# A change to a kernel

A Trainium2 kernel in raw Bass. Each change is traced through the code before it is run; then its result is given, and at the end why.

## The inputs

From the reference program:

~~~python
kernel_name = 'mk_hybrid_d2_jaxref_r8_68a1e7'
~~~

The reference program's inputs, by name, type and shape:

~~~text
L0_attn_a_x: float32 [2, 512, 256]
L0_attn_a_Wq: float32 [256, 2048]
L0_attn_a_Wk: float32 [256, 2048]
L0_attn_a_Wv: float32 [256, 2048]
L0_attn_a_Wo: float32 [2048, 256]
L0_attn_a_betas: float32 [1, 16, 1, 128]
L0_attn_b_Wq: float32 [256, 2048]
L0_attn_b_bq: float32 [2048]
L0_attn_b_Wk: float32 [256, 2048]
L0_attn_b_bk: float32 [2048]
L0_attn_b_Wv: float32 [256, 2048]
L0_attn_b_bv: float32 [2048]
L0_attn_b_Wo: float32 [2048, 256]
L0_attn_b_bo: float32 [256]
L0_ffn_gate_w: float32 [8, 256]
L0_ffn_shared_gate_w: float32 [1, 256]
L0_ffn_shared_gate_up_w: float32 [1408, 256]
L0_ffn_shared_down_w: float32 [256, 704]
L0_ffn_w13: float32 [8, 352, 256]
L0_ffn_w2: float32 [8, 256, 176]
L1_attn_a_Wq: float32 [256, 256]
L1_attn_a_bq: float32 [256]
L1_attn_a_Wk: float32 [64, 256]
L1_attn_a_bk: float32 [64]
L1_attn_a_Wv: float32 [64, 256]
L1_attn_a_bv: float32 [64]
L1_attn_a_Wo: float32 [256, 256]
L1_attn_a_bo: float32 [256]
L1_attn_b_Wq: float32 [256, 256]
L1_attn_b_Wk: float32 [256, 64]
L1_attn_b_Wv: float32 [256, 64]
L1_attn_b_Wout: float32 [256, 256]
L1_ffn_gate_w: float32 [8, 256]
L1_ffn_w1: float32 [8, 256, 352]
L1_ffn_w2: float32 [8, 176, 256]
L1_ffn_sw1: float32 [176, 256]
L1_ffn_sw2: float32 [176, 256]
L1_ffn_sw3: float32 [256, 176]
~~~

## The kernel

This version passes the check below. Parts that the changes do not touch are left out, as marked.

~~~python
from contextlib import ExitStack
import concourse.bass as bass
from concourse import mybir
ALU = mybir.AluOpType
ACT = mybir.ActivationFunctionType
AX = mybir.AxisListType
F32 = mybir.dt.float32
F32R = mybir.dt.float32r
BF16 = mybir.dt.bfloat16
U32 = mybir.dt.uint32
I32 = mybir.dt.int32
P = 128
B, S, D = 2, 512, 256
TOK = B * S
NT = TOK // P
TB = S // P
DC = D // P
HALF = 512
# ... lines 19 to 21 left out
N_EXP, TOP_K, INTER = 8, 2, 176
# ... lines 23 to 27 left out
SH_COLS = SH_DOWN + D
EXP_DOWN = 2 * DC * INTER
EXP_COLS = EXP_DOWN + 2 * D
ROWS = TOP_K * NT
XG_RING, Y_RING = 12, 8
E_PART = EXP_COLS // 2
# ... lines 34 to 40 left out
def f32(ap):
    return ap.bitcast(F32)
def spread(ap, n):
    return ap.unsqueeze(len(ap.shape)).broadcast_to([*ap.shape, n])
# ... lines 45 to 48 left out
        self.engine, self.sem, self.n = engine, sem, 0
# ... lines 50 to 53 left out
def product(pe, out, stationary, moving, first, last):
    (sh, sl), (mh, ml) = stationary, moving
    pe.matmul(out, sh, mh, start=first, stop=False, skip_group_check=True)
    pe.matmul(out, sh, ml, start=False, stop=False, skip_group_check=True)
    return pe.matmul(out, sl, mh, start=False, stop=last, skip_group_check=True)
# ... lines 59 to 77 left out
        self.res = res
# ... lines 79 to 96 left out
        at = slice(half * TB, (half + 1) * TB)
# ... lines 98 to 105 left out
class Norm:
    def __init__(self, nc, ctx, sem, name, res, banks, xn=None, by_segment=False, measured="",
                 by_run=False):
        sb = lambda what, shape: ctx.enter_context(nc.sbuf_tensor(f"{name}_{what}", shape, F32))
        self.res, self.banks, self.by_segment, self.measured, self.by_run = res, banks, by_segment, measured, by_run
        self.xn = sb("xn", [P, NT, D]) if xn is None else xn
        self.of = Moments(sem, "ln", res)
# ... lines 113 to 124 left out
        x, res = self.res.x, self.res
# ... lines 126 to 144 left out
    def turn(self, pe, k, j, tile, c):
        rows = self.xn[:, tile, c * P:(c + 1) * P]
        if self.by_run:
            to = self.banks[k].rearrange("p (m g n) -> p g m n", g=GROUPS, n=RUN)[:, j, :, :]
            return pe.matmul(to, rows, self.res.by_token[:].rearrange("p (m n) -> p m n", n=RUN), start=True, stop=True,
                             skip_group_check=True)
# ... lines 151 to 161 left out
        self.of.root(pool, 1, ready=self.measured in ("moments", "both"))
# ... lines 163 to 179 left out
def ffn_stage(nc, name, res, shared, experts, gate_w, routing, scratch, owner_is_gated, renormalise, measured, out, held_hi=None):
# ... lines 181 to 184 left out
    with ExitStack() as ctx:
        sem = ctx.enter_context(Semaphores(nc, name))
        sb = lambda what, shape, dt=F32: ctx.enter_context(nc.sbuf_tensor(f"{name}_{what}", shape, dt))
        def first_of(what, shape):
            with nc.sbuf_tensor(f"{name}_{what}", shape, F32) as first:
                return first
        banks = [ctx.enter_context(nc.psum_tensor(f"{name}_bank{i}", [P, HALF], F32)) for i in range(8)]
# ... lines 192 to 194 left out
        norm = Norm(nc, ctx, sem, f"{name}_ln", res, [b[:] for b in banks[4:8]], measured=measured)
# ... lines 196 to 198 left out
        w_hi, w_lo = sb("w_hi", [P, held, SH_COLS], F32R), sb("w_lo", [P, held, SH_COLS], F32R)
# ... lines 200 to 221 left out
        probs, row_sum = sb("probs", [P, NT, N_EXP]), sb("row_sum", [P, NT])
# ... lines 223 to 228 left out
        before = sb("before", [P, 2, N_EXP, N_EXP])
        base, upto = sb("base", [P, N_EXP]), sb("upto", [P, N_EXP])
        slot, mine = sb("slot", [P, NT, N_EXP]), sb("mine", [P, TOP_K, NT, N_EXP])
# ... lines 232 to 283 left out
        def _(sp):
# ... lines 285 to 298 left out
            rows = y_rows[0:ROWS * P, :].rearrange("(k t p) d -> p k t d", k=TOP_K, p=P)
# ... lines 300 to 534 left out
        def _(act):
# ... lines 536 to 596 left out
            def x_out(i):
# ... lines 598 to 600 left out
                act.activation(xe_hi[:, i % 2, :], xt_bank[i % 2][:, 0:D], ACT.Copy).then_inc(xe_hi_done, 1)
# ... lines 602 to 606 left out
            def h_out(i):
# ... lines 608 to 610 left out
                act.activation(he_hi[0:IHALF, i % 2, :], ht_bank[i % 2][0:IHALF, 0:D], ACT.Copy).then_inc(he_hi_done, 1)
            def y_out(i):
# ... lines 613 to 615 left out
                act.activation(y[:, i % Y_RING, :], y_bank[i % 2][:, 0:D], ACT.Copy).then_inc(y_done, 1)
# ... lines 617 to 636 left out
        def _(dve):
            then = Chain(dve, step)
            def low(n):
                hi, lo = halves(n)
                dve.wait_ge(raw_hi_done, n + 1)
                dve.tensor_tensor(lo, raw[:, n % 3, :], f32(hi), ALU.subtract).then_inc(raw_lo_done, 1)
            def h_of(n, half):
# ... lines 644 to 650 left out
                dve.tensor_tensor(h_of_chunk(n)[k, half, :], up_rows[k, :], silu_of_chunk(n)[k, half, :], ALU.mult).then_inc(h_done, 1)
            def h_low(n, half):
# ... lines 653 to 656 left out
                dve.tensor_tensor(h_lo[k, n % 2, at], h_of_chunk(n)[k, half, :], f32(h_hi[k, n % 2, at]),
                                  ALU.subtract).then_inc(h_lo_done, 1)
# ... lines 659 to 661 left out
            dve.tensor_tensor(gate_lo[:], gate_raw[:], f32(gate_hi[:]), ALU.subtract).then_inc(gate_split, 1)
# ... lines 663 to 682 left out
            dve.tensor_tensor(shifted[:], logits[:, :, 0:N_EXP], top8[:, :, 0:1].broadcast_to([P, NT, N_EXP]),
                              ALU.subtract).then_inc(shifted_done, 1)
# ... lines 685 to 701 left out
            dve.tensor_tensor(tile_hit[:, :, 2, :], tile_iota.unsqueeze(1).broadcast_to([P, ROWS, TILES]),
                              spread(in_tile[:], TILES), ALU.is_equal).then_inc(tile_hit_done, 1)
# ... lines 704 to 713 left out
            dve.scalar_tensor_tensor(spare[:], found[:, 2, :], 1.0, spare_row, ALU.subtract, ALU.mult).then_inc(spare_done, 1)
# ... lines 715 to 758 left out
            def add_tiles(n):
# ... lines 760 to 762 left out
                for k in range(by_vector):
                    for t in (2 * n, 2 * n + 1):
                        if k:
                            dve.wait_ge(y_added, 2 * by_vector * n + 2 * (k - 1) + t % 2 + 1)
                        dve.scalar_tensor_tensor(res.x[:, t, :], yg[:, k, t, :], token_w[:, t, k:k + 1], res.x[:, t, :],
                                                 ALU.mult, ALU.add).then_inc(y_added, 1)
# ... lines 769 to 780 left out
            def choose():
                for k in range(TOP_K):
                    last = dve.tensor_tensor(mine[:, k, :, :], hit[:, k, :, :], probs[:], ALU.mult)
                then(last)
                then(dve.tensor_reduce(chosen[:].rearrange("p t k -> p k t"), mine[:], AX.X, ALU.add))
            def weigh():
                if renormalise:
# ... lines 788 to 790 left out
                    then(dve.tensor_tensor(token_w[:], chosen[:], spread(row_sum[:], TOP_K), ALU.mult))
                else:
                    then(dve.tensor_copy(token_w[:], chosen[:]))
            def diagonal(half):
                some = slice(half * TB, (half + 1) * TB)
                dve.tensor_tensor(weight_diagonal[:, some, :], res.ident[:].unsqueeze(1).broadcast_to([P, TB, P]), spread(token_w[:, some, 1], P),
                                  ALU.mult).then_inc(diagonal_done, 1)
# ... lines 798 to 805 left out
            def h_of_tile(i):
# ... lines 807 to 809 left out
                dve.tensor_tensor(h_e[:, i % 2, :], u_bank[i % 2][:, INTER:2 * INTER], silu_e[:, i % 2, :],
                                  ALU.mult).then_inc(h_e_done, 1)
            def low_x(i):
                dve.wait_ge(xe_hi_done, i + 1)
                dve.tensor_tensor(xe_lo[:, i % 2, :], xt_bank[i % 2][:, 0:D], f32(xe_hi[:, i % 2, :]), ALU.subtract).then_inc(xe_lo_done, 1)
            def low_h(i):
                dve.wait_ge(he_hi_done, i + 1)
                dve.tensor_tensor(he_lo[0:IHALF, i % 2, :], ht_bank[i % 2][0:IHALF, 0:D], f32(he_hi[0:IHALF, i % 2, :]),
                                  ALU.subtract).then_inc(he_lo_done, 1)
# ... lines 819 to 870 left out
HEADS, DH = 16, 128
GROUP = 4
GROUPS = HEADS // GROUP
WIDE = GROUP * DH
UNIT_OF_ROW = (0, 0, 1, 2)
UNIT_ROWS = ((0, 1), (2,), (3,))
ROW_AT = (0, P, 0, 0)
def wide_stage(nc, name, res, t, by_run):
    scale = 1.0 / DH ** 0.5
    with ExitStack() as ctx:
        sem = ctx.enter_context(Semaphores(nc, name))
        sb = lambda what, shape, dt=F32: ctx.enter_context(nc.sbuf_tensor(f"{name}_{what}", shape, dt))
        banks = [ctx.enter_context(nc.psum_tensor(f"{name}_bank{i}", [P, HALF], F32)) for i in range(8)]
        acc, s_bank, t_bank, o_bank, fill_bank = banks[:2], banks[2:4], banks[4:6], banks[6], banks[7]
# ... lines 885 to 905 stand in the diff
        w_loaded = [sem(f"w_loaded{p}") for p in "kvo"]
        w_hi_done = sem("w_hi_done")
        w_split = [sem(f"w_split{p}") for p in "kvo"]
        bias_loaded, bk_loaded, bv_loaded, bq_scaled = sem("bias_loaded"), sem("bk_loaded"), sem("bv_loaded"), sem("bq_scaled")
        k_ready, v_ready, q_ready = sem("k_ready"), sem("v_ready"), sem("q_ready")
        k_done, v_done, q_done = sem("k_done"), sem("v_done"), sem("q_done")
        scores_ready, max_done, exp_done, inverse_done, probs_done = (
            sem("scores_ready"), sem("max_done"), sem("exp_done"), sem("inverse_done"), sem("probs_done"))
# ... lines 914 to 919 stand in the diff
        group_w = (t["wb_k"], t["wb_v"], t["wb_o"])
        Q_FILLS = 8
        K_FILLS, V_FILLS = [("k", f) for f in range(4)], [("v", f) for f in range(4)]
        Q_ALL = [("q", f) for f in range(Q_FILLS)]
        FILLS_OF = (Q_ALL + K_FILLS + V_FILLS, K_FILLS + V_FILLS)
        FIRST_FILLS = K_FILLS + Q_ALL
        first_values = (fill_bank, o_bank, *t_bank)
        def score_bank(h, r):
            return s_bank[(3 * h + UNIT_OF_ROW[r]) % 2][:, ROW_AT[r]:ROW_AT[r] + (r + 1) * P]
        def turned_bank(h, u):
            return t_bank[(3 * h + u) % 2]
# ... lines 931 to 936 left out
        def fills_of_step(i, b, h, more):
# ... lines 938 to 941 left out
            mine = [(i + b, 1 - b, kind, f) for kind, f in fills[n * h:n * (h + 1)]]
            return [[one] for one in mine] if n == 4 else [[mine[0]], [], [mine[1]], []]
        sem.clear_past()
        block = ctx.enter_context(nc.Block())
# ... lines 946 to 962 stand in the diff
                sp.dma_start(bq[:], t["bb_q"]).then_inc(bias_loaded, 16)
            load(0, load_queries)
            sp.dma_start(bo[:], t["bb_o"].partition_broadcast(P)).then_inc(bias_loaded, 16)
# ... lines 966 to 984 left out
        def _(pool):
            norm.gpsimd(pool)
            def split(i, some):
                for p in some:
# ... lines 989 to 1004 stand in the diff
            pool.wait_ge(bias_loaded, 32)
            if by_run:
# ... lines 1007 to 1023 stand in the diff
            keep_busy(pe, res, acc[0][:], 7)
            norm.tensor(pe)
            keep_busy(pe, res, acc[0][:], 7)
            pe.wait_ge(norm.lo_done, norm.ready(1 if by_run else 0))
            def weights(p, c, at, n):
                w = slice(c * WIDE + at, c * WIDE + at + n)
                return w_hi[:, p, w], w_lo[:, p, w]
            def fill(i, b, kind, f, bank):
                both = lambda c, at: (res.xh[:, c, at], res.xl[:, c, at])
                if kind == "k":
                    if f == 0:
                        pe.wait_ge(w_split[0], i + 1)
                    for c in range(DC):
                        last = product(pe, bank[:], weights(0, c, f * DH, DH), both(c, slice(b * S, (b + 1) * S)),
                                       c == 0, c == DC - 1)
                    last.then_inc(k_ready, 1)
                if kind == "q":
                    for j in range(2):
                        sub = slice((2 * f + j) * DH, (2 * f + j + 1) * DH)
                        for c in range(DC):
                            both_batches = tuple(x[:, c, :].rearrange("p (b n) -> p b n", b=B)[:, :, bass.ds(i * P, P)]
                                                 for x in (res.xh, res.xl))
                            last = product(pe, bank[:, j * B * P:(j + 1) * B * P], (wq_hi[:, c, sub], wq_lo[:, c, sub]),
                                           both_batches, j == 0 and c == 0, c == DC - 1)
                    last.then_inc(q_ready, 1)
                if kind == "v":
                    if f == 0:
                        pe.wait_ge(w_split[1], i + 1)
                    for c in range(DC):
                        last = product(pe, bank[:], both(c, slice(b * S + f * P, b * S + (f + 1) * P)),
                                       weights(1, c, 0, WIDE), c == 0, c == DC - 1)
                    last.then_inc(v_ready, 1)
            def next_fills(fills):
# ... lines 1057 to 1065 stand in the diff
                        read, n = v_done, 4 * U
                    pe.wait_ge(read, n)
                    fill(i, b, kind, f, fill_bank)
            def scores(b, h, n, u):
                if u == 2:
# ... lines 1071 to 1078 stand in the diff
            def turn(h, n, u):
                if u == 2:
                    pe.wait_ge(probs_t_done, 3 * n + 1)
                for r in UNIT_ROWS[u]:
# ... lines 1083 to 1089 stand in the diff
                for j in range(TB):
                    last = pe.matmul(o_bank[:, j * P:S], v[:, b, j, h * DH:(h + 1) * DH], probs_t[:, j, j * P:S],
                                     start=j == 0, stop=j == TB - 1, skip_group_check=True)
                last.then_inc(o_ready, 1)
            def project_out(h, n):
                pe.wait_ge(o_lo_done, n + 1)
                for j in range(TB):
                    at = slice(j * P, (j + 1) * P)
                    last = product(pe, acc[j // 2][:, j % 2 * D:(j % 2 + 1) * D], (o_hi[:, at], o_lo[:, at]),
                                   (w_hi[:, 2, h * D:(h + 1) * D], w_lo[:, 2, h * D:(h + 1) * D]), h == 0 and j % 2 == 0,
                                   h == GROUP - 1)
                last.then_inc(out_done, 1)
            def unit(i, b, more):
                U = B * i + b
                for h in range(GROUP):
                    n = GROUP * U + h
                    head_after = (b, h + 1, n + 1) if h + 1 < GROUP else (1 - b, 0, n + 1)
                    follows = more or h + 1 < GROUP
                    fills = fills_of_step(i, b, h, more)
                    if h and not more:
                        keep_busy(pe, res, fill_bank[:], 4)
# ... lines 1111 to 1117 stand in the diff
                    else:
                        keep_busy(pe, res, fill_bank[:], 8)
                    turn(h, n, 2)
                    if follows:
# ... lines 1122 to 1124 left out
                    if h == 0:
                        pe.wait_ge(v_done, TB * U + TB)
# ... lines 1127 to 1133 left out
                    if h == 0:
                        pe.wait_ge(acc_read, signals(2 * U))
                        pe.wait_ge(w_split[2], i + 1)
                    if not follows:
                        keep_busy(pe, res, fill_bank[:], 4)
# ... lines 1139 to 1145 stand in the diff
                if kind == "q" and f in (0, Q_FILLS // 2):
                    pe.wait_ge(wq_split, 1 if f == 0 else 2)
                if g >= 4:
                    pe.wait_ge(evacuated[FIRST_FILLS[g - 4][0]], FIRST_FILLS[g - 4][1] + 1)
                fill(0, 0, kind, f, ring[g % 4])
            for f in (0, 1):
                fill(0, 0, "v", f, first_values[f])
            pe.wait_ge(q_done, Q_FILLS)
# ... lines 1154 to 1158 left out
            pe.wait_ge(v_done, TB)
            keep_busy(pe, res, o_bank[:], 5)
            units(pe, unit)
            keep_busy(pe, res, fill_bank[:], 9)
        @block.scalar
# ... lines 1164 to 1170 stand in the diff
            act.activation(w_hi[:, 0, :], w_raw[:, 0, :], ACT.Copy).then_inc(k_hi_done, 1)
            norm.high_part(act, 2)
            norm.high_part(act, 3)
# ... lines 1174 to 1184 stand in the diff
                act.wait_ge(turned, 3 * n + u + 1)
                for r in UNIT_ROWS[u]:
                    from_ = turned_bank(h, u)[:, ROW_AT[r]:ROW_AT[r] + (r + 1) * P].rearrange("p (j q) -> p j q", q=P)
                    last = act.activation(probs_t[:, 0:r + 1, r * P:(r + 1) * P], from_, ACT.Copy)
                last.then_inc(probs_t_done, 1)
            def unit(i, b, more):
                U = B * i + b
                for h in range(GROUP):
# ... lines 1193 to 1195 left out
                    def next_fills(fills):
                        for i1, b1, kind, f in fills:
                            if kind == "k":
# ... lines 1199 to 1204 stand in the diff
                        exponentials(*after, 0)
                    turned_back(h, n, 2)
                    if follows:
# ... lines 1208 to 1210 left out
                    act.activation(o_hi[:], o_bank[:], ACT.Copy).then_inc(o_hi_done, 1)
# ... lines 1212 to 1214 left out
                    next_fills(fills[2] + fills[3])
            act.wait_ge(bk_loaded, 16)
            for f in range(GROUP):
# ... lines 1218 to 1223 stand in the diff
                exponentials(0, 0, u)
            units(act, unit)
        @block.vector
        def _(dve):
# ... lines 1228 to 1231 left out
            norm.low_part(dve, 0)
            norm.low_part(dve, 1)
            dve.wait_ge(k_hi_done, 1)
# ... lines 1235 to 1244 stand in the diff
            def evacuated(i, b, kind, f, bank):
# ... lines 1246 to 1257 stand in the diff
                    dve.wait_ge(v_ready, TB * (B * i + b) + f + 1)
                    dve.tensor_tensor(v[:, b, f, :], bank[:], bv[:], ALU.add).then_inc(v_done, 1)
            def row_max(h, n, u):
                dve.wait_ge(scores_ready, 3 * n + u + 1)
                for r in UNIT_ROWS[u]:
                    dve.tensor_reduce(neg_max[:, 4 * h + r:4 * h + r + 1], score_bank(h, r), AX.X, ALU.max,
                                      negate=True).then_inc(max_done, 1)
            def normalise(h, n, u):
                for r in UNIT_ROWS[u]:
                    one = row_sum[:, 4 * h + r:4 * h + r + 1]
# ... lines 1268 to 1274 stand in the diff
                for t in range(half * TB, (half + 1) * TB):
# ... lines 1276 to 1281 stand in the diff
                    dve.tensor_tensor(two, acc[a][:].rearrange("p (t d) -> p t d", d=D), two, ALU.add).then_inc(acc_read, 1)
            def unit(i, b, more):
                U = B * i + b
                for h in range(GROUP):
# ... lines 1286 to 1288 left out
                    def next_fills(fills):
                        for one in fills:
                            evacuated(*one, fill_bank)
# ... lines 1292 to 1298 left out
                    dve.tensor_tensor(o_lo[:], o_bank[:], f32(o_hi[:]), ALU.subtract).then_inc(o_lo_done, 1)
# ... lines 1300 to 1302 left out
                        normalise(*after, 2)
                    next_fills(fills[2] + fills[3])
                    if not more and h == 1:
# ... lines 1306 to 1312 stand in the diff
                row_max(0, 0, u)
            for f in (2, 3):
                evacuated(0, 0, "v", f, first_values[f])
            for u in (0, 1):
# ... lines 1317 to 1323 stand in the diff
PER_KV = Q_HEADS // KV_HEADS
SLOT = P // KV_HEADS
GQ_COLS = DC * P + D
GK_COLS = 2 * DC * P
WHOLE = 2 * P
def causal_gqa_stage(nc, name, res, t, held_hi):
    RING = 4
    with ExitStack() as ctx:
        sem = ctx.enter_context(Semaphores(nc, name))
        sb = lambda what, shape, dt=F32: ctx.enter_context(nc.sbuf_tensor(f"{name}_{what}", shape, dt))
        pairs = [ctx.enter_context(nc.psum_tensor(f"{name}_pair{i}", [P, 2, HALF], F32)) for i in range(RING)]
        norm = Norm(nc, ctx, sem, f"{name}_ln", res, [pairs[k // 2][:, k % 2, :] for k in range(NHALF * DC)], measured="first")
# ... lines 1336 to 1338 left out
        w_raw = sb("w_raw", [P, PER_KV, GQ_COLS])
        w_hi, w_lo = sb("w_hi", [P, PER_KV, GQ_COLS], F32R), sb("w_lo", [P, PER_KV, GQ_COLS], F32R)
        turn_q, turn_k = sb("turn_q", [P, S]), sb("turn_k", [P, S])
        columns, bv = sb("columns", [P, PER_KV + 4]), sb("bv", [P, P])
        bq, bk = columns[:, 0:PER_KV], columns[:, PER_KV:PER_KV + 1]
        low_rows, high_rows, shift_rows = (columns[:, PER_KV + 1 + n:PER_KV + 2 + n] for n in range(3))
        ident, pick = sb("ident_r", [P, P], F32R), sb("pick", [P, P], F32R)
        k = sb("k", [P, TOK])
        k_hi, k_lo, k_shift = (sb(what, [P, TOK], F32R) for what in ("k_hi", "k_lo", "k_shift"))
        v = sb("v", [P, NT, P])
        q, q_hi = sb("q", [P, S]), sb("q_hi", [P, S], F32R)
# ... lines 1350 to 1357 left out
        kv_hi_done, kv_split, wq_hi_done, wq_split, wo_hi_done, wo_split = (
            sem("kv_hi_done"), sem("kv_split"), sem("wq_hi_done"), sem("wq_split"), sem("wo_hi_done"), sem("wo_split"))
        shift_cleared, picks_made = sem("shift_cleared"), sem("picks_made")
        k_ready, k_rotated, k_hi_done, k_lo_done, k_shift_done = (
            sem("k_ready"), sem("k_rotated"), sem("k_hi_done"), sem("k_lo_done"), sem("k_shift_done"))
        v_ready, v_done = sem("v_ready"), sem("v_done")
        q_ready, q_rotated, q_hi_done, q_split = sem("q_ready"), sem("q_rotated"), sem("q_hi_done"), sem("q_split")
# ... lines 1365 to 1380 left out
        def ring_order():
            both = lambda kind, U, n, some=(0, 1): [(kind, U, n, h) for h in some]
            order = [("norm", 0), ("norm", 1), ("keys", 0), ("q", 0), ("values", 0)]
# ... lines 1384 to 1405 left out
        ring = ring_order()
        place = {step: n for n, step in enumerate(ring)}
# ... lines 1408 to 1415 left out
        def read(step):
# ... lines 1417 to 1419 left out
            if kind == "keys":
                return k_rotated, B
            if kind == "values":
                return v_done, at[0] + 1
# ... lines 1424 to 1433 left out
        def _(sp):
            sp.dma_start(kv_raw[:], t["wc_kv"]).then_inc(kv_loaded, 16)
            whole = t["wc_q"].rearrange("c p n -> p c n")
            sp.dma_start(w_raw[:, :, wq], whole[:, :, wq]).then_inc(wq_loaded, 16)
# ... lines 1438 to 1440 left out
            sp.dma_start(w_raw[:, :, wo], whole[:, :, wo]).then_inc(wo_loaded, 16)
            for one in range(N_EXP):
                sp.dma_start(f32(held_hi[:, one, :]), t["experts1_parts"][0][one]).then_inc(held_loaded, 16)
            sp.wait_ge(held_loaded, 16 * N_EXP)
        @block.gpsimd
        def _(pool):
            norm.gpsimd(pool)
            pool.wait_ge(norm.normed, NT)
            pool.wait_ge(wq_hi_done, 1)
            for c in range(PER_KV):
                pool.tensor_tensor(w_lo[:, c, wq], w_raw[:, c, wq], f32(w_hi[:, c, wq]), ALU.subtract).then_inc(wq_split, 1)
            pool.memset(f32(shift[:]), 0.0).then_inc(shift_cleared, 1)
            pool.wait_ge(wo_hi_done, 1)
            pool.tensor_tensor(w_lo[:, :, wo], w_raw[:, :, wo], f32(w_hi[:, :, wo]), ALU.subtract).then_inc(wo_split, 1)
            following.root(pool, 0)
        @block.tensor
        def _(pe):
# ... lines 1458 to 1460 left out
            def take(*step):
                if place[step] >= RING:
                    pe.wait_ge(*read(ring[place[step] - RING]))
                return held(*step)
            def keys(b):
# ... lines 1466 to 1480 left out
            def project_q(U):
                b, c = divmod(U, PER_KV)
                pe.wait_ge(wq_split, c + 1)
# ... lines 1484 to 1487 left out
                last.then_inc(q_ready, 1)
            def natural(U, r):
                to = [take("natural", U, r, h) for h in range(2)]
                b = U // PER_KV
                if r == 3:
                    pe.wait_ge(q_split, U + 1)
                    pe.wait_ge(k_lo_done, b + 1)
# ... lines 1495 to 1499 left out
                for g in range(KV_HEADS):
                    last = pe.matmul(to[g // 2][:, g % 2, r * P:n], res.ident_bf[:], res.causal[:], start=False, stop=True,
                                     skip_group_check=True)
                    if g % 2:
                        last.then_inc(nat_ready, 1)
            def shift_queries(U):
# ... lines 1506 to 1511 left out
                for r in range(TB):
                    last = pe.matmul(to[:, r * P:(r + 1) * P], shift[:, r, :], ident[:], start=False, stop=True,
                                     skip_group_check=True)
                last.then_inc(shift_ready, 1)
            def scores_of(U, j, g, part, to):
# ... lines 1517 to 1519 left out
                pe.matmul(to[:, g % 2, 0:n], k_part[slot(g), at], q_part[slot(g), :], start=part == 0, stop=False,
                          skip_group_check=True)
# ... lines 1522 to 1527 left out
            def step(U, x):
# ... lines 1529 to 1533 left out
                if x == 0:
                    pe.wait_ge(q_split, V + 1)
                    pe.wait_ge(k_lo_done, b + 1)
                queries_shifted(U, j)
                for part in range(2):
                    for g in range(KV_HEADS):
                        if g // 2 == p:
                            pe.matmul(for_max[:, g % 2, 0:n], q_both[slot(g), V % 3, r * P:n],
                                      (k_hi, k_lo)[part][slot(g), b * S:b * S + n], start=part == 0, stop=False,
                                      skip_group_check=True)
                        else:
                            scores_of(U, j, g, part, for_exp)
                for g in (2 * p, 2 * p + 1):
                    last = pe.matmul(for_max[:, g % 2, r * P:n], res.ident_bf[:], res.causal[:], start=False, stop=True,
                                     skip_group_check=True)
# ... lines 1549 to 1562 left out
            def attend(U, j):
                b = U // PER_KV
                pe.wait_ge(exp_done, scores_count(U, j, 0))
                if j == 0:
                    take("att", U)
                    pe.wait_ge(v_done, b + 1)
# ... lines 1569 to 1705 left out
        def _(dve):
# ... lines 1707 to 1713 left out
                dve.scalar_tensor_tensor(k[:, batch(b)], held("keys", 0)[:, b, :], bk, turn_k[:],
                                         ALU.add, ALU.mult).then_inc(k_rotated, 1)
# ... lines 1716 to 1723 left out
            def add_ones(b):
                dve.wait_ge(v_ready, b + 1)
                from_ = held("values", b)[:].rearrange("p a (t n) -> p (a t) n", n=WHOLE)[:, :, 0:P]
# ... lines 1727 to 1770 left out
            def add_to_stream(n):
                b = OUTS[n][0] // PER_KV
                mine = res.x[:, b * TB:(b + 1) * TB, :]
# ... lines 1774 to 1842 left out
def rms_gqa_stage(nc, name, res, t):
    with ExitStack() as ctx:
        sem = ctx.enter_context(Semaphores(nc, name))
        sb = lambda what, shape, dt=F32: ctx.enter_context(nc.sbuf_tensor(f"{name}_{what}", shape, dt))
        banks = [ctx.enter_context(nc.psum_tensor(f"{name}_bank{i}", [P, HALF], F32)) for i in range(8)]
        acc, s_bank, o_banks, sum_bank = banks[:2], banks[2:6], banks[6:8], banks[7]
        norm = Norm(nc, ctx, sem, f"{name}_ln", res, [b[:] for b in s_bank], measured="first")
# ... lines 1850 to 1853 left out
        w_raw = sb("w_raw", [P, PER_KV, GQ_COLS])
        w_hi, w_lo = sb("w_hi", [P, PER_KV, GQ_COLS], F32R), sb("w_lo", [P, PER_KV, GQ_COLS], F32R)
# ... lines 1856 to 1865 left out
        k_hi, k_lo = sb("k_hi", [P, TOK], F32R), sb("k_lo", [P, TOK], F32R)
        q_hi, q_both = sb("q_hi", [P, S], F32R), sb("q_both", [P, 2, S], F32R)
# ... lines 1868 to 1874 left out
        kv_loaded, w_loaded, loaded = sem("kv_loaded"), sem("w_loaded"), sem("loaded")
        kv_hi_done, kv_split, wq_hi_done, wq_split, wo_hi_done, wo_split = (
# ... lines 1877 to 1880 left out
        v_ready, v_done, sums_read, rms_step, rms_done = (
# ... lines 1882 to 1884 left out
        k_hi_done, k_lo_done, q_hi_done, q_split = sem("k_hi_done"), sem("k_lo_done"), sem("q_hi_done"), sem("q_split")
# ... lines 1886 to 1898 left out
        def ring(m):
# ... lines 1900 to 1954 left out
        def _(pe):
# ... lines 1956 to 2024 left out
            def scores(s, h):
# ... lines 2026 to 2029 left out
                keys = slice(b * S + j * P, b * S + (j + 1) * P)
# ... lines 2031 to 2100 left out
        def _(act):
# ... lines 2102 to 2128 left out
            for s in range(TB * UNITS):
# ... lines 2130 to 2135 left out
                for g in range(KV_HEADS):
                    act.wait_ge(scores_ready, 4 * s + g + 1)
                    act.activation(exps[:, s % 2, g, :], s_bank[g][:], ACT.Exp,
                                   scale=rms[:, b, 1, j:j + 1]).then_inc(exp_done, 1)
# ... lines 2140 to 2272 left out
SEG = 64
PAIRS = S // (2 * SEG)
SEGS = S // SEG
# ... lines 2276 to 2279 left out
SLOTS = 3 + HEADS // GROUP
def recurrent_stage(nc, name, res, t):
    scale = 1.0 / DH ** 0.5
    with ExitStack() as ctx:
        sem = ctx.enter_context(Semaphores(nc, name))
        sb = lambda what, shape, dt=F32: ctx.enter_context(nc.sbuf_tensor(f"{name}_{what}", shape, dt))
        def first_of(what, shape):
            with nc.sbuf_tensor(f"{name}_{what}", shape, F32) as first:
# ... lines 2288 to 2293 left out
        norm = Norm(nc, ctx, sem, f"{name}_ln", res, [w[:] for w in work],
                    flat[:, (SEGS + 1) * WIDE - NT * D:].rearrange("p (t d) -> p t d", d=D), True)
        w_hi = sb("w_hi", [P, SLOTS, DC * WIDE], F32R)
        w_raw = first_of("w_raw", [P, SLOTS, DC * WIDE])
        w_lo = sb("w_lo", [P, SLOTS, DC * WIDE], F32R)
# ... lines 2299 to 2311 left out
        probs, probs_t = sb("probs", [P, 2, SEGS, SEG]), sb("probs_t", [P, PAIRS, P])
# ... lines 2313 to 2315 left out
        expert_split = ExpertSplit(nc, ctx, sem, name, res, t["experts0"], t["experts0_parts"], E_PART)
        w_loaded = [sem(f"w_loaded{i}") for i in range(SLOTS)]
        w_split = [sem(f"w_split{i}") for i in range(SLOTS)]
# ... lines 2319 to 2322 left out
        k_ready, q_ready, kq_read, sigma_done = sem("k_ready"), sem("q_ready"), sem("kq_read"), sem("sigma_done")
        v_ready, v_done, sigma_turned, sigma_k_done = sem("v_ready"), sem("v_done"), sem("sigma_turned"), sem("sigma_k_done")
# ... lines 2325 to 2852 left out
class ExpertSplit:
    def __init__(self, nc, ctx, sem, name, res, experts, parts, columns):
        sb = lambda what, dt: ctx.enter_context(nc.sbuf_tensor(f"{name}_{what}", [P, columns], dt))
        self.res, self.experts, self.parts, self.columns = res, experts, parts, columns
        self.hi, self.lo = sb("e_hi", F32R), sb("e_lo", F32R)
        self.loaded, self.hi_done, self.lo_done, self.stored = (
            sem("e_raw_loaded"), sem("e_hi_done"), sem("e_lo_done"), sem("e_stored"))
    def piece(self, pool, n, expert, at, first=False):
        cols = slice(at, at + self.columns)
        of = lambda whole: whole[bass.ds(expert, 1), :, cols].rearrange("a p n -> (a p) n")
        if not first:
            pool.wait_ge(self.stored, 32 * n)
        pool.dma_start(f32(self.lo[:]), of(self.experts)).then_inc(self.loaded, 16)
        pool.wait_ge(self.loaded, 16 * n + 16)
        half = self.columns // 2
        for h in range(2):
            some = slice(h * half, (h + 1) * half)
            pool.tensor_tensor(self.hi[:, some], f32(self.lo[:, some]), self.res.zero[:].broadcast_to([P, half]), ALU.add).then_inc(self.hi_done, 1)
        for h in range(2):
            some = slice(h * half, (h + 1) * half)
            pool.wait_ge(self.hi_done, 2 * n + h + 1)
            pool.tensor_tensor(self.lo[:, some], f32(self.lo[:, some]), f32(self.hi[:, some]), ALU.subtract).then_inc(self.lo_done, 1)
        pool.dma_start(of(self.parts[0]), f32(self.hi[:])).then_inc(self.stored, 16)
        pool.wait_ge(self.lo_done, 2 * n + 2)
        pool.dma_start(of(self.parts[1]), f32(self.lo[:])).then_inc(self.stored, 16)
    def end(self, pool, n):
        pool.wait_ge(self.stored, 32 * n)
class Residual:
    def __init__(self, nc, ctx):
        sb = lambda what, shape, dt=F32: ctx.enter_context(nc.sbuf_tensor(what, shape, dt))
        self.x = sb("x", [P, NT, D])
        self.xh, self.xl = sb("xn_t_hi", [P, DC, TOK], F32R), sb("xn_t_lo", [P, DC, TOK], F32R)
        self.ident, self.by_token = sb("ident", [P, P]), sb("by_token", [P, P])
# ... lines 2886 to 2888 left out
        self.zero = sb("zero", [P, 1])
# ... lines 2890 to 2894 left out
        sem = ctx.enter_context(Semaphores(nc, "start"))
# ... lines 2896 to 2920 left out
def build_program(nc, t, out, stages=STAGES):
    with ExitStack() as ctx:
        res = Residual(nc, ctx)
# ... lines 2924 to 2927 left out
        rows = [nc.dram_tensor("normed_rows", (TOK, D), F32, kind="Internal").ap(),
                nc.dram_tensor("expert_rows", ((ROWS + TILES) * P, D), F32, kind="Internal").ap()]
# ... lines 2930 to 2932 left out
        for n, kind in enumerate(stages):
# ... lines 2934 to 2954 left out
        at = slice(k * P, min((k + 1) * P, len(gate)))
# ... lines 2956 to 2973 left out
    at = 0
# ... lines 2975 to 3070 left out
~~~

## The check

Each version is built for the chip and then run in the instruction-level simulator with its race detector on. The run must end, and the outputs must be finite and agree with the reference within bounds. A version can fail by a data race, a semaphore race, a deadlock, NaN or inf, wrong values, a read of memory that it has not written, or a refusal by the build. The simulator fills memory that was never written with NaN and refuses most reads of bytes that still belong to an earlier tile.

## Change 1, to the kernel above

~~~diff
--- before.py
+++ after.py
@@ -885,21 +885,26 @@
         ring = (*s_bank, *t_bank)
         norm = Norm(nc, ctx, sem, f"{name}_ln", res, [b[:] for b in ring], measured="first", by_run=by_run)
         following = Moments(sem, "next_ln", res)
-        scratch = sb("scratch", [P, 2 * TB, HALF])
-        wq_raw = scratch[:].rearrange("p (c a) n -> p c (a n)", c=DC)
-        probs = scratch[:].rearrange("p (u r) n -> p u r n", u=2)
-        probs_t = sb("probs_t", [P, TB, HALF])
+        HEAD_PROBS = TB * (TB + 1) // 2 * P
+        scratch = sb("scratch", [P, 2 * HEAD_PROBS + TB * HALF])
+        wq_raw = scratch[:, 0:DC * HEADS * DH].rearrange("p (c n) -> p c n", c=DC)
+        probs_t = scratch[:, 2 * HEAD_PROBS:2 * HEAD_PROBS + TB * HALF].rearrange("p (j n) -> p j n", n=HALF)
+        def probs(h, r, first, last):
+            at = h % 2 * HEAD_PROBS + r * (r + 1) // 2 * P
+            return scratch[:, at + first:at + last]
         wq_hi, wq_lo = sb("wq_hi", [P, DC, HEADS * DH], F32R), sb("wq_lo", [P, DC, HEADS * DH], F32R)
-        w_raw = sb("w_raw", [P, 3, DC * WIDE])
+        w_raw = sb("w_raw", [P, 2, DC * WIDE])
         w_hi, w_lo = sb("w_hi", [P, 3, DC * WIDE], F32R), sb("w_lo", [P, 3, DC * WIDE], F32R)
         bq, bk, bv = sb("bq", [P, HEADS]), sb("bk", [P, GROUP]), sb("bv", [P, WIDE])
         bo = sb("bo", [P, D])
-        q_next = sb("q_next", [P, GROUP * S])
-        q, k, v = sb("q", [P, B, GROUP * S]), sb("k", [P, B, GROUP, S]), sb("v", [P, B, TB, WIDE])
+        q_next = norm.xn[:].rearrange("p t d -> p (t d)")
+        q_hi, q_lo = sb("q_hi", [P, B, GROUP * S], F32R), sb("q_lo", [P, B, GROUP * S], F32R)
+        k_hi, k_lo = sb("k_hi", [P, B, GROUP, S], F32R), sb("k_lo", [P, B, GROUP, S], F32R)
+        v = sb("v", [P, B, TB, WIDE])
         neg_max, row_sum = sb("neg_max", [P, 4 * GROUP]), sb("row_sum", [P, 4 * GROUP])
         o_hi, o_lo = sb("o_hi", [P, S], F32R), sb("o_lo", [P, S], F32R)
         if by_run:
-            expert_split = ExpertSplit(nc, ctx, sem, name, res, t["experts1"], t["experts1_parts"], E_PART)
+            expert_split = ExpertSplit(nc, ctx, sem, name, res, t["experts1"], t["experts1_parts"], E_PART // 2)
         wq_loaded = [sem(f"wq_loaded{a}") for a in range(2)]
         q_half = lambda a: slice(a * HEADS // 2 * DH, (a + 1) * HEADS // 2 * DH)
         wq_hi_done, wq_split = sem("wq_hi_done"), sem("wq_split")
@@ -914,6 +919,7 @@
         turned, probs_t_done = sem("turned"), sem("probs_t_done")
         o_ready, o_hi_done, o_lo_done, out_done = sem("o_ready"), sem("o_hi_done"), sem("o_lo_done"), sem("out_done")
         k_hi_done, q_moved = sem("k_hi_done"), sem("q_moved")
+        k_lo_done, q_hi_done = sem("k_lo_done"), sem("q_hi_done")
         bo_added, acc_read, exp_first = sem("bo_added"), sem("acc_read"), sem("exp_first")
         exp_of_zero = sb("exp_of_zero", [P, 1])
         x_stored, x_back = sem("x_stored"), sem("x_back")
@@ -946,17 +952,17 @@
         @block.sync
         def _(sp):
             def load(i, between=None):
-                sp.wait_ge(k_done, B * GROUP * i)
+                sp.wait_ge(k_lo_done, B * GROUP * i)
                 sp.dma_start(bk[:], t["bb_k"][bass.ds(i, 1), :, :].rearrange("a p n -> (a p) n")).then_inc(bk_loaded, 16)
-                sp.wait_ge(w_split[0], i)
+                sp.wait_ge(w_split[2], i)
                 sp.dma_start(w_raw[:, 0, :], group_w[0][bass.ds(i, 1), :, :].rearrange("a p n -> (a p) n")).then_inc(w_loaded[0], 16)
                 if between is not None:
                     between()
                 sp.wait_ge(v_done, B * TB * i)
                 sp.dma_start(bv[:], t["bb_v"][bass.ds(i, 1), :].rearrange("a n -> (a n)").partition_broadcast(P)).then_inc(bv_loaded, 16)
                 for p in (1, 2):
-                    sp.wait_ge(w_split[p], i)
-                    sp.dma_start(w_raw[:, p, :], group_w[p][bass.ds(i, 1), :, :].rearrange("a p n -> (a p) n")).then_inc(w_loaded[p], 16)
+                    sp.wait_ge(*((w_split[1], i) if p == 1 else (w_split[0], i + 1)))
+                    sp.dma_start(w_raw[:, p % 2, :], group_w[p][bass.ds(i, 1), :, :].rearrange("a p n -> (a p) n")).then_inc(w_loaded[p], 16)
             def load_queries():
                 for a in range(2):
                     sp.dma_start(wq_raw[:, :, q_half(a)], t["wb_q"][:, :, q_half(a)]).then_inc(wq_loaded[a], 16)
@@ -989,16 +995,18 @@
                     used = (k_ready, v_ready, out_done)[p]
                     pool.wait_ge(used, B * GROUP * i)
                     pool.wait_ge(w_loaded[p], 16 * i + 16)
-                    pool.tensor_tensor(w_hi[:, p, :], w_raw[:, p, :], res.zero[:].broadcast_to([P, DC * WIDE]),
+                    pool.tensor_tensor(w_hi[:, p, :], w_raw[:, p % 2, :], res.zero[:].broadcast_to([P, DC * WIDE]),
                                        ALU.add).then_inc(w_hi_done, 1)
                     pool.wait_ge(w_hi_done, 3 * i + p)
-                    pool.tensor_tensor(w_lo[:, p, :], w_raw[:, p, :], f32(w_hi[:, p, :]),
+                    pool.tensor_tensor(w_lo[:, p, :], w_raw[:, p % 2, :], f32(w_hi[:, p, :]),
                                        ALU.subtract).then_inc(w_split[p], 1)
             def move_q(i):
                 pool.wait_ge(scores_ready, 3 * B * GROUP * i)
                 pool.wait_ge(q_done, Q_FILLS * (i + 1))
-                pool.tensor_tensor(q[:, 1, :], q_next[:], res.zero[:].broadcast_to([P, GROUP * S]),
+                pool.tensor_tensor(q_hi[:, 1, :], q_next, res.zero[:].broadcast_to([P, GROUP * S]),
                                    ALU.add).then_inc(q_moved, 1)
+                pool.wait_ge(q_moved, 2 * i + 1)
+                pool.tensor_tensor(q_lo[:, 1, :], q_next, f32(q_hi[:, 1, :]), ALU.subtract).then_inc(q_moved, 1)
             split(0, (1, 2))
             move_q(0)
             pool.wait_ge(norm.normed, NT)
@@ -1007,17 +1015,17 @@
                 pool.wait_ge(x_back, 16 * 2 * B)
             pool.tensor_tensor(res.x[:], res.x[:], bo[:].unsqueeze(1).broadcast_to([P, NT, D]), ALU.add).then_inc(bo_added, 1)
             if by_run:
-                for n in range(4):
-                    expert_split.piece(pool, n, n // 2, n % 2 * E_PART, n == 0)
+                for n in range(8):
+                    expert_split.piece(pool, n, n // 4, n % 4 * (E_PART // 2), n == 0)
             for i in range(1, GROUPS):
                 for p in range(3):
                     split(i, (p,))
                     if by_run and p < 2:
-                        for n in range(4 * i + 2 * p, 4 * i + 2 * p + 2):
-                            expert_split.piece(pool, n, n // 2, n % 2 * E_PART)
+                        for n in range(8 * i + 4 * p, 8 * i + 4 * p + 4):
+                            expert_split.piece(pool, n, n // 4, n % 4 * (E_PART // 2))
                 move_q(i)
             if by_run:
-                expert_split.end(pool, 2 * N_EXP)
+                expert_split.end(pool, 4 * N_EXP)
             following.root(pool, 0)
         @block.tensor
         def _(pe):
@@ -1057,9 +1065,9 @@
                 for i, b, kind, f in fills:
                     U = B * i + b
                     if f:
-                        read, n = {"k": (k_done, 4 * U + f), "q": (q_done, Q_FILLS * i + f), "v": (v_done, 4 * U + f)}[kind]
+                        read, n = {"k": (k_lo_done, 4 * U + f), "q": (q_done, Q_FILLS * i + f), "v": (v_done, 4 * U + f)}[kind]
                     elif kind == "v":
-                        read, n = k_done, 4 * U + 4
+                        read, n = k_lo_done, 4 * U + 4
                     elif kind == "k" and b == 0:
                         read, n = q_done, Q_FILLS * (i + 1)
                     else:
@@ -1071,8 +1079,9 @@
                     pe.wait_ge(exp_done, 4 * n + 2)
                 for r in UNIT_ROWS[u]:
                     to = score_bank(h, r)
-                    pe.matmul(to, q[:, b, h * S + r * P:h * S + (r + 1) * P], k[:, b, h, 0:(r + 1) * P],
-                              start=r == UNIT_ROWS[u][0], stop=False, skip_group_check=True)
+                    rows, keys = slice(h * S + r * P, h * S + (r + 1) * P), slice(0, (r + 1) * P)
+                    product(pe, to, (q_hi[:, b, rows], q_lo[:, b, rows]), (k_hi[:, b, h, keys], k_lo[:, b, h, keys]),
+                            r == UNIT_ROWS[u][0], False)
                     last = pe.matmul(to[:, r * P:(r + 1) * P], res.ident_bf[:], res.causal[:],
                                      start=False, stop=True, skip_group_check=True)
                 last.then_inc(scores_ready, 1)
@@ -1083,7 +1092,7 @@
                     pe.wait_ge(probs_done, 4 * n + r + 1)
                     for j in range(r + 1):
                         at = ROW_AT[r] + j * P
-                        last = pe.transpose(turned_bank(h, u)[:, at:at + P], probs[:, h % 2, r, j * P:(j + 1) * P], res.ident[:])
+                        last = pe.transpose(turned_bank(h, u)[:, at:at + P], probs(h, r, j * P, (j + 1) * P), res.ident[:])
                 last.then_inc(turned, 1)
             def attend(b, h, n):
                 pe.wait_ge(probs_t_done, 3 * n + 3)
@@ -1111,7 +1120,7 @@
                     turn(h, n, 0)
                     turn(h, n, 1)
                     if h + 1 == GROUP and more and b == 0:
-                        pe.wait_ge(q_moved, i + 1)
+                        pe.wait_ge(q_moved, 2 * i + 2)
                     if follows:
                         pe.wait_ge(exp_done, 4 * n + 3)
                         scores(*head_after, 0)
@@ -1139,7 +1148,7 @@
                     if more or h + 1 == GROUP:
                         project_out(h, n)
                     next_fills(fills[3])
-            evacuated = {"k": k_done, "q": q_done, "v": v_done}
+            evacuated = {"k": k_lo_done, "q": q_done, "v": v_done}
             for g, (kind, f) in enumerate(FIRST_FILLS):
                 if g == 2:
                     pe.wait_ge(norm.lo_done, norm.ready(1))
@@ -1164,7 +1173,7 @@
         def _(act):
             def high_q(a):
                 act.wait_ge(wq_loaded[a], 16)
-                act.activation(wq_hi[:, :, q_half(a)], wq_raw[:, :, q_half(a)], ACT.Copy).then_inc(wq_hi_done, 1)
+                act.activation(wq_hi[:, :, q_half(a)], wq_raw[:, :, q_half(a)], ACT.Copy, scale=scale).then_inc(wq_hi_done, 1)
             norm.high_part(act, 0)
             norm.high_part(act, 1)
             act.wait_ge(w_loaded[0], 16)
@@ -1174,11 +1183,18 @@
             high_q(0)
             def k_evacuated(U, b, f, bank):
                 act.wait_ge(k_ready, GROUP * U + f + 1)
-                act.activation(k[:, b, f, :], bank[:], ACT.Identity, bias=bk[:, f:f + 1]).then_inc(k_done, 1)
+                act.activation(k_hi[:, b, f, :], bank[:], ACT.Identity, bias=bk[:, f:f + 1]).then_inc(k_done, 1)
+            def high_queries(i, f, bank):
+                act.wait_ge(q_ready, Q_FILLS * i + f + 1)
+                for j in range(2):
+                    s = 2 * f + j
+                    last = act.activation(q_hi[:, 0, :].rearrange("p (t s) -> p s t", s=HEADS)[:, s, :],
+                                          bank[:, j * B * P:j * B * P + P], ACT.Identity, bias=bq[:, s:s + 1])
+                last.then_inc(q_hi_done, 1)
             def exponentials(h, n, u):
                 for r in UNIT_ROWS[u]:
                     act.wait_ge(max_done, 4 * n + max(r, 1) + 1)
-                    act.activation(probs[:, h % 2, r, 0:(r + 1) * P], score_bank(h, r), ACT.Exp,
+                    act.activation(probs(h, r, 0, (r + 1) * P), score_bank(h, r), ACT.Exp,
                                    bias=neg_max[:, 4 * h + r:4 * h + r + 1],
                                    accum_out=row_sum[:, 4 * h + r:4 * h + r + 1]).then_inc(exp_done, 1)
             def turned_back(h, n, u):
@@ -1199,6 +1215,8 @@
                                 if f == 0:
                                     act.wait_ge(bk_loaded, 16 * i1 + 16)
                                 k_evacuated(B * i1 + b1, b1, f, fill_bank)
+                            if kind == "q":
+                                high_queries(i1, f, fill_bank)
                     turned_back(h, n, 0)
                     turned_back(h, n, 1)
                     if follows:
@@ -1218,6 +1236,9 @@
                 k_evacuated(0, 0, f, ring[f])
                 if f == 1:
                     high_q(1)
+            act.wait_ge(bq_scaled, 1)
+            for f in range(Q_FILLS):
+                high_queries(0, f, ring[(GROUP + f) % 4])
             act.activation(exp_of_zero[:], res.zero[:], ACT.Exp).then_inc(exp_first, 1)
             act.wait_ge(wq_split, 2)
             for u in range(3):
@@ -1235,10 +1256,18 @@
             dve.tensor_tensor(w_lo[:, 0, :], w_raw[:, 0, :], f32(w_hi[:, 0, :]), ALU.subtract).then_inc(w_split[0], 1)
             norm.low_part(dve, 2)
             norm.low_part(dve, 3)
+            def low_keys(U, b, f, bank):
+                dve.wait_ge(k_done, GROUP * U + f + 1)
+                dve.scalar_tensor_tensor(k_lo[:, b, f, :], bank[:], bk[:, f:f + 1], f32(k_hi[:, b, f, :]),
+                                         ALU.add, ALU.subtract).then_inc(k_lo_done, 1)
             for a in range(2):
                 dve.wait_ge(wq_hi_done, a + 1)
-                dve.tensor_tensor(wq_lo[:, :, q_half(a)], wq_raw[:, :, q_half(a)], f32(wq_hi[:, :, q_half(a)]),
-                                  ALU.subtract).then_inc(wq_split, 1)
+                dve.scalar_tensor_tensor(wq_lo[:, :, q_half(a)], wq_raw[:, :, q_half(a)], scale, f32(wq_hi[:, :, q_half(a)]),
+                                         ALU.mult, ALU.subtract).then_inc(wq_split, 1)
+                if a == 0:
+                    dve.wait_ge(bk_loaded, 16)
+                    for f in range(2):
+                        low_keys(0, 0, f, ring[f])
             dve.wait_ge(bias_loaded, 32)
             dve.tensor_scalar(bq[:], bq[:], scale, None, ALU.mult).then_inc(bq_scaled, 1)
             dve.wait_ge(bq_scaled, 1)
@@ -1246,12 +1275,17 @@
                 if kind == "q":
                     dve.wait_ge(q_ready, Q_FILLS * i + f + 1)
                     subs = slice(2 * f, 2 * f + 2)
-                    for b1, to in ((0, q[:, 0, :]), (1, q_next[:])):
-                        last = dve.scalar_tensor_tensor(
-                            to.rearrange("p (t s) -> p s t", s=HEADS)[:, subs, :],
-                            bank[:].rearrange("p (s b t) -> p s b t", s=2, b=B)[:, :, b1, :], scale,
-                            spread(bq[:, subs], P), ALU.mult, ALU.add)
+                    from_ = bank[:].rearrange("p (s b t) -> p s b t", s=2, b=B)
+                    dve.wait_ge(q_hi_done, Q_FILLS * i + f + 1)
+                    dve.tensor_tensor(q_next.rearrange("p (t s) -> p s t", s=HEADS)[:, subs, :], from_[:, :, 1, :],
+                                      spread(bq[:, subs], P), ALU.add)
+                    for j in range(2):
+                        mine = lambda x: x[:, 0, :].rearrange("p (t s) -> p s t", s=HEADS)[:, 2 * f + j, :]
+                        last = dve.scalar_tensor_tensor(mine(q_lo), from_[:, j, 0, :], bq[:, 2 * f + j:2 * f + j + 1],
+                                                        f32(mine(q_hi)), ALU.add, ALU.subtract)
                     last.then_inc(q_done, 1)
+                if kind == "k":
+                    low_keys(B * i + b, b, f, bank)
                 if kind == "v":
                     if f == 0:
                         dve.wait_ge(bv_loaded, 16 * i + 16)
@@ -1268,7 +1302,7 @@
                     dve.wait_ge(exp_done, 4 * n + r + 1)
                     dve.reciprocal(one, one).then_inc(inverse_done, 1)
                     dve.wait_ge(inverse_done, 4 * n + r + 1)
-                    mine = probs[:, h % 2, r, 0:(r + 1) * P]
+                    mine = probs(h, r, 0, (r + 1) * P)
                     dve.tensor_scalar(mine, mine, one, None, ALU.mult).then_inc(probs_done, 1)
             def measure(half, rows_final):
                 dve.wait_ge(acc_read, rows_final)
@@ -1276,6 +1310,7 @@
                     following.stats(dve, t)
                 following.moments(dve, half)
             def add_to_stream(U, b):
+                dve.wait_ge(bo_added, 1)
                 dve.wait_ge(out_done, GROUP * (U + 1))
                 for a in range(2):
                     two = res.x[:, b * TB + 2 * a:b * TB + 2 * a + 2, :]
@@ -1306,7 +1341,8 @@
                         measure(0, signals(2 * U))
                 add_to_stream(U, b)
             for g, (kind, f) in enumerate(FIRST_FILLS):
-                evacuated(0, 0, kind, f, ring[g % 4])
+                if kind == "q" or f >= 2:
+                    evacuated(0, 0, kind, f, ring[g % 4])
             for f in (0, 1):
                 evacuated(0, 0, "v", f, first_values[f])
             for u in (0, 1):
@@ -1317,7 +1353,6 @@
                 normalise(0, 0, u)
             row_max(0, 0, 2)
             normalise(0, 0, 2)
-            dve.wait_ge(bo_added, 1)
             units(dve, unit)
             measure(1, signals(2 * B * GROUPS))
 Q_HEADS, KV_HEADS, HD = 16, 4, 16
~~~

### Trace

1. Hunks in order.
- Buffers: `scratch` becomes [P, 4608] and holds `wq_raw`, a packed `probs(h, r, ..)` and `probs_t`. `w_raw` goes from 3 slots to 2. `q_next` becomes a view of `norm.xn`. `q` and `k` become hi/lo pairs. The ExpertSplit pieces are halved.
- Semaphores: `k_lo_done` and `q_hi_done` are new.
- SP: `bk` waits on `k_lo_done`; slot 0 of `w_raw` is shared by k and o.
- Pool: `p % 2` slots, a two-step `move_q`, 8 + 24 pieces.
- PE: k waits renamed, scores become a three-matmul `product`, `probs(...)` is read by transposes, and the `q_moved` wait becomes 2i+2.
- ACT: `wq_hi` is scaled, `k_hi` is written, `high_queries` is new.
- DVE: `low_keys` is new, `wq_lo` is scaled, q evacuation is rewritten, and the `bo_added` wait moves into `add_to_stream`.

2. Overlay of `scratch`. HEAD_PROBS = 10·128 = 1280; the probs halves are 0..2559 and `probs_t` is 2560..4607. `wq_raw` is 2·16·128 = 4096 columns, so it lies under both. Could probs be written while `wq_raw` is still read? ACT runs `act.wait_ge(wq_split, 2)` before the first exponentials, and `wq_split` is incremented by the DVE reads, which themselves wait for `wq_hi_done`. Both reader sets are covered. Row r starts at r(r+1)/2·128: 0, 128, 384, 768, with lengths 128..512 ending at 1280, so rows do not overlap. `attend` reads `probs_t[:, j, j*P:S]`; `turned_back` writes j ≤ r at columns r, exactly that triangle.

3. Slots of `w_raw`: p=0 and p=2 use slot 0, p=1 uses slot 1. For i=0 the o load waits `w_split[0]` ≥ 1, incremented by the DVE subtraction, which follows ACT's read through `k_hi_done`. For i=1 the k load waits `w_split[2]` ≥ 1 (Pool's split(0, (1, 2))), then o waits `w_split[0]` ≥ 2 from split(1, (0,)). That split needs only `w_loaded[0]` ≥ 32 and `k_ready` ≥ 8, neither behind SP's o load. At i=3 the same with 3 and 4. SP now stops on `w_split[0]` ≥ 1 before the `bo` load. The printed DVE path to it is two `low_part` calls and `k_hi_done`, none needing `bo`.

4. `q_next` on `norm.xn`: NT·D = 8·256 = 2048 = GROUP·S, so the view fits. Are transposes still reading xn when DVE writes it? The write follows `q_ready`, set by a PE matmul issued after `norm.tensor(pe)`; the Trainium skill's TensorE page states that matmuls start and complete in program order. The printed reader of xn is `turn`. Later q fills of group i+1 run in unit b=1, after PE passed `q_moved` ≥ 2i+2 at b=0, h=3, so Pool's two reads have ended. Pool's second step waits 2i+1, which its own first increment of trip i gives: 1, 3, 5, 7.

5. Start-up order, with ring bank g % 4. ACT: high_q(0), k0, k1, high_q(1), k2, k3, wait `bq_scaled`, queries 0..7. DVE: wq_lo(0), low_keys 0 and 1, wq_lo(1), scale bq, then k2, k3 and q0..q7. PE puts k0..k3 without ring waits; at g=4 it needs `wq_split` 1 and `k_lo_done` 1; at g=8, q4, it needs `wq_split` 2 and `q_done` 1. Is there a cycle? DVE's wq_lo(1) needs high_q(1), which needs k_ready 2; that needs only `w_split[0]` and the norm. `bq_scaled` needs wq_lo(1) and `bias_loaded`. No back edge appears. DVE's filter `kind == "q" or f >= 2` skips exactly the two keys done early, so `low_keys` runs once for each of f = 0..3.

6. PSUM sharing. Could ACT and DVE read one bank together? `low_keys` waits `k_done` ≥ 4U+f+1, incremented by the ACT read of that bank; the q branch waits `q_hi_done` ≥ 8i+f+1, put on the second of ACT's two reads in a FIFO engine. PE refills after `k_lo_done` or `q_done`, the later reader. The collision the PSUM page warns of is excluded.

7. Shapes and values of q. The fill writes columns j·256 + b·128; ACT reads `j*B*P` to +128, batch 0; DVE takes `from_[:, j, 0, :]` and `from_[:, :, 1, :]`. Targets `(t s) -> s t` with s=16 give [P, 128] or [P, 2, 128]. `bq` is already scaled and the scale moved into wq_hi and wq_lo: hi = round(wq·scale), lo = wq·scale − hi. The lo parts are (bank + bias) − hi, consistent with ACT's single affine. No scale is applied twice.

8. Scores. `product(..., r == UNIT_ROWS[u][0], False)` sets start on only the first of its three matmuls; row 1 of unit 0 finds cleared bits in its disjoint columns and then accumulates, and the causal matmul closes. Is every operand written by then? The k f=0 fill of batch 0 waits `q_done`, k f waits `k_lo_done` 4U+f, and v f=0 waits 4U+4. In unit b=1, scores of the next group's head 0 need only key head 0, covered when k1 was filled. Batch 1 queries come under `q_moved`. Writes of q_hi/q_lo batch 0 follow `q_ready` in unit b=1, after all batch 0 scores in PE order.

9. Loop trips: DVE now waits on ACT inside its fills. The call places of `next_fills` on ACT and DVE are partly left out; what prints puts `fills[2] + fills[3]` last on both, after `normalise(*after, 2)` on DVE. The fills[0] and fills[1] positions cannot be traced; nothing printed forms a cycle.

10. Expert pieces: E_PART = 608, so 304, halves 152. Pieces 0..7, then 8i+4p..+4 for i=1..3 end at 31: eight experts by four. `end(32)` matches 2·16·32 = 1024.

11. `bo_added`: the first DVE read of `res.x` after the start is in `add_to_stream`, now with the wait first; `measure` waits on `acc_read`, which follows. Covered.

12. Space in bytes per partition. Scratch 18432, wq pair 32768, w_raw 8192, w pair 24576, bq/bk/bv/bo 3152, q pair 32768, k pair 32768, v 16384, neg_max and row_sum 128, o 4096, xn 8192, e pair 2432: 183888. Residual x 8192, xh and xl 16384, ident and by_token 1024: 25600. Sum 209488, against about 208 KiB from the SBUF page: about 3,300 left for small hidden tensors (moments, causal, ident_bf). Before the change the sum was 11904 lower. The named bf16 masks take about 512, and the moments look like some hundreds. It appears to fit, narrowly; hidden lines hold the rest.

13. Weighing. Every printed access has its ordering line. The riskiest new access is `q_next` over `norm.xn`, closed by `dve.wait_ge(q_ready, ...)` behind the PE transposes. Remaining doubts are the tight SBUF total and the unseen fill positions. The forecast is that the version passes, with a build refusal for space as the likeliest alternative.

Verdict before the run: it passes the check (chance of passing: 77 in 100).

### Result

The version passed the check. It also gave the right result on a Trainium2 chip.

## Why change 1 passed

A near version failed with a data race:

~~~text
RaceCondition: Single-core race (core 0)
WRITE(s2_bk) without proper synchronization with prior op READ(s2_bk) which is DVE instruction #800, but this WRITE is only synchronized with DVE instructions through #797. The current op is SDMA packets on HWDGE queue of SP (qSPDynamicHW) engines 0,1,2,3,4,5,6,7,8,9,10,11,12,13,14,15 (#111 on engine 0).
[cut]
~~~

From that version to this one:

~~~diff
--- before.py
+++ after.py
@@ -953,5 +953,5 @@
         def _(sp):
             def load(i, between=None):
-                sp.wait_ge(k_done, B * GROUP * i)
+                sp.wait_ge(k_lo_done, B * GROUP * i)
                 sp.dma_start(bk[:], t["bb_k"][bass.ds(i, 1), :, :].rearrange("a p n -> (a p) n")).then_inc(bk_loaded, 16)
                 sp.wait_ge(w_split[2], i)
~~~

The change gives `bk` a second reader. ACT still reads it in `k_evacuated`, and DVE now reads `bk[:, f:f + 1]` in `low_keys`, after `dve.wait_ge(k_done, GROUP * U + f + 1)`. SP reloads `bk` for each group, so the reload has to follow the DVE reads. `sp.wait_ge(k_lo_done, B * GROUP * i)` keeps this: at i = 1 it demands 8, one increment for each of the eight `low_keys` reads of group 0. Each of those follows its ACT read through `k_done`, so one wait covers both readers.

The near version differs only in waiting on `k_done`, which ACT increments before DVE's read. The message names that pair: the write of `s2_bk` by SDMA packets on SP's HWDGE queue, against the read that is DVE instruction #800, with the write ordered only through #797. In the kernel before the change `k_done` was enough, since the printed key evacuation read `bk` on ACT alone.

The rule comes from the code and the message: a reload has to follow every read of the buffer, and where the earlier reads are ordered before the last reader's, as here through `k_done`, a wait on the last reader's semaphore covers them all. The near version was not run on the chip.

The trace in hindsight. The forecast was right, but no step tested the deciding place: step 1 lists "`bk` waits on `k_lo_done`" and nothing returns to it, while step 13 names `q_next` as riskiest.

Step 3: "needs only `w_loaded[0]` ≥ 32 and `k_ready` ≥ 8" omits `w_hi_done` ≥ 3, which Pool's own increment meets. Step 9: "last on both" is wrong for DVE, where `if not more and h == 1` with `measure(0, signals(2 * U))` follows.

The sum 209488 and the growth 11904 recount. Step 12's allowance for hidden tensors is a guess, and step 9 rests on left-out fill calls. The pass settles for this version that the space fits and that those calls neither deadlock nor race in the simulator.

To carry over. When a change makes a second engine read a buffer that a DMA reloads in a loop, check that the reload's wait covers the later read too, for instance through a semaphore incremented by the later reader, itself ordered after the earlier one, and not only the earlier read.
